# A change to a kernel

A Trainium2 kernel in raw Bass. Each change is traced through the code before it is run; then its result is given, and at the end why.

## The inputs

From the reference program:

~~~python
kernel_name = 'mk_audio_tower_d1_tok_audfeat768_r4_3a4d3a'
~~~

The reference program's inputs, by name, type and shape:

~~~text
x: float32 [8, 750, 192]
L0_tok_w_dw: float32 [192, 1, 7]
L0_tok_b_dw: float32 [192]
L0_tok_w_pw: float32 [192, 192, 1]
L0_tok_b_pw: float32 [192]
L0_tok_gamma: float32 [192]
L0_tok_beta: float32 [192]
L0_attn_w_qkv: float32 [192, 768]
L0_attn_temp: float32 [12, 1]
L0_attn_w_out: float32 [768, 192]
L0_attn_b_out: float32 [192]
L0_ffn_g1: float32 [192]
L0_ffn_b1: float32 [192]
L0_ffn_g2: float32 [192]
L0_ffn_b2: float32 [192]
L0_ffn_Wr: float32 [192]
L0_ffn_br: float32 []
L0_ffn_Wq: float32 [192, 192]
L0_ffn_bq: float32 [192]
L0_ffn_Wk: float32 [192, 192]
L0_ffn_bk: float32 [192]
L0_ffn_Wv: float32 [192, 192]
L0_ffn_bv: float32 [192]
L0_ffn_Wo: float32 [192, 192]
L0_ffn_bo: float32 [192]
L0_ffn_Wm: float32 [192, 192]
L0_ffn_bm: float32 [192]
L0_ffn_W1: float32 [192, 768]
L0_ffn_bf1: float32 [768]
L0_ffn_W2: float32 [768, 192]
L0_ffn_bf2: float32 [192]
~~~

## The kernel

This version passes the check below. Parts that the changes do not touch are left out, as marked.

~~~python
import concourse.bass as bass
from concourse import mybir
from contextlib import ExitStack
B, S, D, K = 8, 750, 192, 7
N = S // 2
P, T = 125, 3
C, CT = 96, 2
H1, IT = 12, 6
KF = N // 2 + 1
KL = D // 2 + 1
DV = D + 2
NE = N + 1
SEL = int(round(0.15 * N))
Q = 64
EPS = 1e-5
class Signal:
    def __init__(self, sem, per_batch):
        self.sem, self.per_batch = sem, per_batch
    def of(self, b, j=None):
        return self.sem, b * self.per_batch + (self.per_batch if j is None else j)
    def before(self, b, j=None):
        j = self.per_batch if j is None else j
        return self.sem, b * self.per_batch + (j - self.per_batch)
def audio_tower(nc, dram, out):
    fp32, bf16, fp32r = mybir.dt.float32, mybir.dt.bfloat16, mybir.dt.float32r
    ALU, ACT, AX = mybir.AluOpType, mybir.ActivationFunctionType, mybir.AxisListType
    with ExitStack() as ctx:
        def sb(name, shape, dt=fp32):
            return ctx.enter_context(nc.sbuf_tensor(name, shape, dt))
        def signal(name, per_batch=1):
            return Signal(ctx.enter_context(nc.semaphore(name)), per_batch)
        x_in = sb("x_in", [C, CT, S + 6])
        w_dw = sb("w_dw_sb", [C, CT, K + 1])
        w_pw = sb("w_pw_sb", [C + 1, CT, D])
        dft_n = sb("dft_n_sb", [P, T, 2 * KF])
        dft_d = sb("dft_d_sb", [C, 2, CT, KL])
        ident = sb("ident_sb", [128, 128])
        rows = sb("rows_sb", [P, 8, D])
        w_qkv = sb("w_qkv_sb", [C, 2, CT, IT * 128], fp32r)
        temp = sb("temp_sb", [128, IT])
        head_mask = sb("head_mask_sb", [128, IT, 32])
        low_rows = sb("low_rows_sb", [128, 1])
        head_sel = sb("head_sel_sb", [128, IT, 128], fp32r)
        w_out = sb("w_out_sb", [128, IT, D])
        w_k = sb("w_k_sb", [C, 2, CT, D], fp32r)
        b_k = sb("b_k_sb", [C, CT])
        w_v = sb("w_v_sb", [C + 1, 2, CT, DV], fp32r)
        w_q = sb("w_q_sb", [C + 1, CT, D])
        w_o = sb("w_o_sb", [C + 1, CT, D])
        w_m = sb("w_m_sb", [C + 1, CT, D])
        w_mp = sb("w_mp", [C + 1, 2, CT, D], fp32r)
        q_mask = sb("q_mask_sb", [C, 2])
        parity = sb("parity_sb", [C, 2])
        pair = sb("pair_sb", [128, 32])
        fold = sb("fold_sb", [128, Q])
        later = sb("later_sb", [P, P])
        slot = sb("slot_sb", [Q, 1])
        w_1 = sb("w_1_sb", [C, 2, CT, IT * 128], fp32r)
        b_1 = sb("b_1_sb", [128, IT])
        w_2 = sb("w_2_sb", [128, IT, D])
        half3 = sb("half3", [P, 2, T])
        ones = sb("ones", [P, C])
        ones_bf = sb("ones_bf", [P, Q], bf16)
        res = sb("res", [P, T, D])
        res_q = sb("res_q", [P, T, D])
        zed = sb("zed", [P, T, D])
        n2T = sb("n2T", [C, 2, CT, NE], fp32r)
        dw = sb("dw", [C + 1, CT, S])
        even = sb("even", [P, T, D])
        pooled_h = sb("pooled_h", [P, T, D])
        scratch = sb("scratch", [128, 2, CT * NE])
        fc = scratch[0:C, 0].rearrange("c (t n) -> c t n", n=NE)
        fs = scratch[0:C, 1].rearrange("c (t n) -> c t n", n=NE)
        sines = even[:, :, 0:KL]
        xh = even
        xhT = sb("xhT", [C, 2, CT, NE], fp32r)
        def norm_buffers(n):
            return (sb(f"st{n}", [P, T, 6]), sb(f"ag{n}", [P, T, 2]), sb(f"ve{n}", [P, T]), sb(f"rs{n}", [P, T]),
                    sb(f"gate{n}", [1, 1]))
        ln1, ln2, ln3, ln5 = (norm_buffers(n) for n in (1, 2, 3, 5))
        w_s = sb("w_s", [128, IT, NE])
        w_sq = sb("w_sq", [128, IT, NE])
        nrm = sb("nrm", [128, IT])
        rnrm = sb("rnrm", [128, IT])
        rhead = sb("rhead", [128, IT, 32])
# ... lines 86 to 98 left out
        nT = sb("nT", [C + 1, 2, CT, NE], fp32r)
# ... lines 100 to 116 left out
        head_sel32 = probs[:, :, 0:128]
        w_k32 = kT[:].rearrange("c t n -> c (t n)")[:, 0:CT * D].rearrange("c (t d) -> c t d", d=D)
        w_v32 = v[0:C + 1].rearrange("c t n -> c (t n)")[:, 0:CT * (D + 1)].rearrange("c (t d) -> c t d", d=D + 1)
        probsT = sb("probsT", [P, IT, T, 128])
        spreader = sb("spreader", [128, IT, 32])
        cx0 = sb("cx0", [C, CT, Q])
        cx1 = sb("cx1", [C, CT, Q])
        cxT = sb("cxT", [C + 1, CT, Q])
        att = sb("att", [Q, D])
        w_qkv32 = probsT[0:C].rearrange("c j t q -> c (j t q)")[:, 0:CT * IT * 128].rearrange("c (t i) -> c t i", t=CT)
        w_1_32 = w_qkv32
        n2 = sb("n2", [P, T, D])
        h2 = sb("h2", [P, T, D])
        table_hint = sb("table_hint", [1, 1])
        gelu = sb("gelu", [128, IT, NE])
        res_f = sb("res_f", [P, T, D])
        y_out = res_f
        xb = ctx.enter_context(nc.psum_tensor("xb", [128, 2, 512], fp32))
        yb = ctx.enter_context(nc.psum_tensor("yb", [128, 2, 512], fp32))
        zb = ctx.enter_context(nc.psum_tensor("zb", [128, 4, 512], fp32))
        taps_in = signal("taps_in", 16)
        first_in = signal("first_in", 16)
        x_ready = signal("x_ready", 16)
        dft_in = signal("dft_in", 16)
        norm_in = signal("norm_in", 16)
# ... lines 142 to 146 left out
        pads, highs, lows = signal("pads"), signal("highs"), signal("lows")
# ... lines 148 to 155 left out
        xh_done, xhT_ready, xhT_high, xhT_done = signal("xh_done", T), signal("xhT_ready"), signal("xhT_high", CT), signal("xhT_done", CT)
# ... lines 157 to 180 left out
        ql_ready, qmax_done, prob_done = signal("ql_ready", CT), signal("qmax_done", IT), signal("prob_done", IT)
        prT_ready, prT_done = signal("prT_ready", IT), signal("prT_done", IT)
        pv_ready, rsum_done, spreader_done = signal("pv_ready"), signal("rsum_done"), signal("spreader_done")
        rsT_ready, cx0_done, cx1_done, cxT_done = signal("rsT_ready"), signal("cx0_done"), signal("cx1_done"), signal("cxT_done")
        ao_ready, att_done = signal("ao_ready"), signal("att_done")
        mix_ready, h2_done = signal("mix_ready", 2), signal("h2_done", 2)
        hz_done, h12_done = signal("hz_done"), signal("h12_done")
        bn5, ag5, ve5, rs5 = signal("bn5"), signal("ag5"), signal("ve5"), signal("rs5")
        n2t_done, n2_done = signal("n2t_done", T), signal("n2_done", T)
        n2T_ready, n2T_high, n2T_done = signal("n2T_ready"), signal("n2T_high"), signal("n2T_done")
        w1_ready, gelu_done = signal("w1_ready", IT), signal("gelu_done", IT)
        w2_ready, y_done, stored = signal("w2_ready", 2), signal("y_done", 2), signal("stored", 16)
        block = ctx.enter_context(nc.Block())
        def tok(t):
            return slice(P * t, P * (t + 1))
        def chan(c):
            return slice(C * c, C * (c + 1))
        def pieces(dst, name, cols=slice(None)):
            dst = dst if isinstance(dst, bass.AP) else dst[:]
            n = dst.shape[0]
            cut = n - n % 16
            src = dram[name]
            return [(dst[r0:r1, cols], src[r0:r1, cols]) for r0, r1 in ((0, cut), (cut, n)) if r1 > r0]
# ... lines 204 to 208 left out
                 + pieces(rows, "rows", slice(2, 8)))
        rests = [x for dst, name in (
            (w_out, "w_out"), (w_k32, "w_k"), (w_v32, "w_v"), (w_m, "w_m"), (w_2, "w_2"), (w_q, "w_q"), (w_o, "w_o"),
            (b_k, "b_k"), (q_mask, "q_mask"), (parity, "parity"), (pair, "pair"), (fold, "fold"), (later, "later"), (slot, "slot"), (b_1, "b_1"),
            (nsT[C:C + 1, 0, :], "ones_q"), (cxT[C:C + 1, 0, :], "ones_q2")) for x in pieces(dst, name)]
        PADS, WEIGHTS = 6, 5
        FILLS, SELECTORS = 5, 6
        FIRST, DFT, NORM, QKV, HEAD, REST = (16 * len(x) for x in (firsts, dfts, norms, qkvs, heads, rests))
        def split_parts(k):
            weight, parts = ((w_qkv32, w_qkv), (w_1_32, w_1), (w_k32, w_k), (w_v32, w_v), (w_m[:], w_mp))[k]
            return weight, parts[:, 0, :, 0:weight.shape[-1]], parts[:, 1, :, 0:weight.shape[-1]]
        def pipeline(eng, step):
            step(0, None, None, 1)
            step(1, 0, None, 2)
            step(2, 1, 0, 3)
            with eng.Fori(3, B - 1) as i:
                step(i, i - 1, i - 2, i + 1)
            step(B - 1, B - 2, B - 3, None)
            step(None, B - 1, B - 2, None)
            step(None, None, B - 1, None)
        def frames(t):
            return xb[0:P, t] if t < 2 else zb[0:P, 3]
        def score_bank(j):
            return (zb[:, 0], zb[:, 1], yb[:, 0], yb[:, 1], zb[:, 0], zb[:, 1])[j]
        def first(b):
            return isinstance(b, int) and b == 0
        def ends(b):
            return isinstance(b, int) and b == B - 1
        @block.sync
        def _(sp):
            sp.dma_start(w_dw[:], dram["w_dw"]).then_inc(taps_in.sem, 16)
            sp.dma_start(x_in[:], dram["x"][0]).then_inc(x_ready.sem, 16)
            for dst, src in firsts:
                sp.dma_start(dst, src).then_inc(first_in.sem, 16)
            for dst, src in dfts:
                sp.dma_start(dst, src).then_inc(dft_in.sem, 16)
            for dst, src in norms:
                sp.dma_start(dst, src).then_inc(norm_in.sem, 16)
            for dst, src in qkvs:
                sp.dma_start(dst, src).then_inc(qkv_in.sem, 16)
            for dst, src in heads:
                sp.dma_start(dst, src).then_inc(head_in.sem, 16)
            def load(b):
                sp.wait_ge(*dw_done.before(b))
                sp.dma_start(x_in[:], dram["x"][b]).then_inc(x_ready.sem, 16)
            load(1)
            for dst, src in rests:
                sp.dma_start(dst, src).then_inc(rest_in.sem, 16)
            sp.wait_ge(lows.sem, 1)
            sp.dma_start(w_qkv32, dram["w_1"]).then_inc(w_1_in.sem, 16)
            def store(b):
                done, ring = y_done.of(b)[1], stored.before(b)[1]
                if not first(b):
                    done, ring = (v if isinstance(v, int) else sp.snap(v) for v in (done, ring))
                    sp.wait_ge(stored.sem, ring)
                sp.wait_ge(y_done.sem, done)
                sp.wait_ge(first_in.sem, FIRST)
                sp.dma_start(out[b].rearrange("(t p) d -> p t d", p=P), y_out[:]).then_inc(stored.sem, 16)
            load(2)
            load(3)
            load(4)
            store(0)
            with sp.Fori(3, B - 2) as i:
                load(i + 2)
                store(i - 2)
            store(B - 4)
            for b in range(B - 3, B - 1):
                store(b)
            for k, (t0, t1) in enumerate(((0, 2), (2, 3))):
                sp.wait_ge(*y_done.of(B - 1, k + 1))
                sp.dma_start(out[B - 1].rearrange("(t p) d -> p t d", p=P)[:, t0:t1], y_out[:, t0:t1, :]).then_inc(stored.sem, 16)
            sp.wait_ge(stored.sem, 16 * B + 16)
        @block.vector
        def _(dve):
# ... lines 283 to 287 left out
            def stats(src, buffers, bn):
                for t in range(T):
                    ins = dve.bn_stats(buffers[0][:, t, :], src[:, t, :])
                ins.then_inc(bn.sem, 1)
# ... lines 292 to 298 left out
            def plus_eps(buffers, ve):
                dve.tensor_scalar(buffers[2][:], buffers[1][:, :, 1], EPS, None, ALU.add).then_inc(ve.sem, 1)
# ... lines 301 to 333 left out
            def split_low(k):
                weight, high, low = split_parts(k)
                dve.wait_ge(highs.sem, 1 if k == 0 else WEIGHTS)
                dve.tensor_tensor(low, weight, high, ALU.subtract).then_inc(lows.sem, 1)
# ... lines 338 to 358 left out
            def spectrum_center(b):
                aggregate(b, ln1, bn1, ag1)
                plus_eps(ln1, ve1)
                for t in range(T):
                    dve.scalar_tensor_tensor(out=res[:, t, :], in0=res[:, t, :], scalar=ln1[1][:, t, 0:1], in1=rows[:, 0, :],
                                             op0=ALU.subtract, op1=ALU.mult).then_inc(lnt_done.sem, 1)
            def spectrum_norm(b):
                dve.wait_ge(*rs1.of(b))
# ... lines 367 to 372 left out
                aggregate(b, ln2, bn2, ag2)
                plus_eps(ln2, ve2)
            def second_norm(b):
                dve.wait_ge(*rs2.of(b))
                if not first(b):
                    dve.wait_ge(*xhT_ready.before(b))
                for t in range(T):
                    dve.tensor_scalar(xh[:, t, :], res[:, t, :], ln2[1][:, t, 0:1], ln2[3][:, t:t + 1],
                                      ALU.subtract, ALU.mult).then_inc(xh_done.sem, 1)
            def front_input(b):
                for c in range(CT):
                    dve.wait_ge(*xhT_high.of(b, c + 1))
                    dve.tensor_tensor(xhT[:, 1, c, 0:N], xb[0:C, c, 0:N], xhT[:, 0, c, 0:N], ALU.subtract).then_inc(xhT_done.sem, 1)
            def token_norms(b):
                if first(b):
                    dve.wait_ge(head_in.sem, HEAD)
                    dve.tensor_tensor(head_mask[:], head_mask[:], temp[:].unsqueeze(2).to_broadcast([128, IT, 32]), ALU.mult)
                dve.wait_ge(*sq_done.of(b))
                dve.tensor_scalar(nrm[:], nrm[:], 1e-24, None, ALU.max).then_inc(rn1.sem, 1)
                dve.wait_ge(*rn1.of(b))
                dve.reciprocal(rnrm[:], nrm[:]).then_inc(rn2.sem, 1)
                dve.wait_ge(*rn2.of(b))
                dve.tensor_tensor(rhead[:], head_mask[:], rnrm[:].unsqueeze(2).to_broadcast([128, IT, 32]), ALU.mult)\
                   .then_inc(rhead_done.sem, 1)
            def token_max(b):
                dve.wait_ge(*lg_ready.of(b))
                dve.tensor_reduce(lgm[:, 0:1], xb[:, 0, 0:N], AX.X, ALU.max, negate=True).then_inc(lmax_done.sem, 1)
            def token_softmax(b):
                dve.wait_ge(*lexp_done.of(b))
# ... lines 402 to 405 left out
                dve.wait_ge(*pi_steps.of(b, 2))
                dve.reciprocal(pi[:, N:NE], lgm[:, 3:4]).then_inc(pi_steps.sem, 1)
                dve.wait_ge(*pi_steps.of(b, 4))
                dve.tensor_copy(pi_high[:], pi[:]).then_inc(pi_steps.sem, 1)
# ... lines 410 to 414 left out
            def token_products(b, j0, j1):
                for j in range(j0, j1):
                    dve.wait_ge(*pib_ready.of(b, j + 1))
                    dve.tensor_tensor(u[:, j, :], w_s[:, j, :], xb[:, j % 2, 0:NE], ALU.mult).then_inc(u_done.sem, 1)
                    if j > 0:
                        dots_of(b, j - 1)
                if j1 == IT:
                    dots_of(b, IT - 1)
            def dots_of(b, j):
                dve.wait_ge(*u_done.of(b, j + 1))
                dve.tensor_tensor_reduce(out=junk[:, j % 2, 0:N], in0=u[:, j, 0:N], in1=w_s[:, j, 0:N], scale=1.0, scalar=0.0,
                                         op0=ALU.mult, op1=ALU.add, accum_out=dots[:, j:j + 1]).then_inc(dots_done.sem, 1)
# ... lines 427 to 455 left out
            def third_norm_end(b):
                dve.wait_ge(*rs3.of(b))
                for t in range(T):
                    dve.wait_ge(*nrt_done.of(b, t + 1))
                    dve.scalar_tensor_tensor(out=nr[:, t, 0:D], in0=nr[:, t, 0:D], scalar=rs34[:, 1, t:t + 1], in1=rows[:, 4, :],
                                             op0=ALU.mult, op1=ALU.add).then_inc(nr_done.sem, 1)
            def block_input(b):
                if not first(b):
                    dve.wait_ge(*h2_done.before(b))
                for t in range(T):
                    dve.tensor_scalar(zed[:, t, :], res[:, t, :], ln3[1][:, t, 0:1], rs34[:, 0, t:t + 1],
                                      ALU.subtract, ALU.mult).then_inc(z_done.sem, 1)
            def pooled_row(b):
                dve.wait_ge(*pwm_high.of(b))
                dve.tensor_tensor(w_mp[C:C + 1, 1, 1, :], w_m[C:C + 1, 1, :], w_mp[C:C + 1, 0, 1, :], ALU.subtract)\
                   .then_inc(pwm_low.sem, 1)
            def routed_input(b):
                dve.wait_ge(*nT_high.of(b))
                dve.tensor_tensor(nT[0:C, 1, :, 0:N], zb[0:C, 0:2, 0:N], nT[0:C, 0, :, 0:N], ALU.subtract).then_inc(nT_done.sem, 1)
            def score_row(b):
                dve.wait_ge(*sc_row_high.of(b))
                dve.tensor_tensor(nT[C:C + 1, 1, 1, 0:N], zb[C:C + 1, 2, 0:N], nT[C:C + 1, 0, 1, 0:N], ALU.subtract)\
                   .then_inc(sc_row_done.sem, 1)
            def scores(b):
                dve.wait_ge(*sexp_done.of(b))
                dve.tensor_scalar(sexp[:], sexp[:], 1.0, None, ALU.add).then_inc(sc_steps.sem, 1)
                dve.wait_ge(*sc_steps.of(b, 1))
                dve.reciprocal(nr[:, :, D], sexp[:]).then_inc(sc_steps.sem, 1)
# ... lines 484 to 507 left out
            def pooled_columns(b):
                dve.wait_ge(*pl_turned.of(b))
                if not first(b):
                    dve.wait_ge(*pwm_ready.before(b))
                dve.tensor_copy(pl[:], zb[0:C, 1, 2 * D:2 * D + CT]).then_inc(pl_done.sem, 1)
            def slots(b):
                dve.wait_ge(*rk_ready.of(b))
                if not first(b):
                    dve.wait_ge(*mix_ready.before(b))
                dve.tensor_scalar(putT[:, 0:N], zb[0:Q, 3, 0:N], slot[:], None, ALU.is_equal).then_inc(putT_done.sem, 1)
# ... lines 518 to 525 left out
            def attention_max(b, j):
                dve.wait_ge(*ql_ready.of(b, 1 + j // 3))
                if j == 0 and not first(b):
                    dve.wait_ge(*prob_done.before(b))
                dve.tensor_reduce(nmax[:, j:j + 1], score_bank(j)[:, 0:N], AX.X, ALU.max, negate=True).then_inc(qmax_done.sem, 1)
# ... lines 531 to 549 left out
            def attention_out(b):
                dve.wait_ge(*ao_ready.of(b))
                dve.wait_ge(*ms_done.of(b))
                if not first(b):
                    dve.wait_ge(*mix_ready.before(b))
                dve.tensor_tensor(att[:], zb[0:Q, 1, 0:D], msel[:], ALU.subtract).then_inc(att_done.sem, 1)
            def fifth_norm(b):
                if not first(b):
# ... lines 558 to 567 left out
                if not first(b):
                    dve.wait_ge(*n2T_ready.before(b))
                for t in range(T):
                    dve.scalar_tensor_tensor(out=n2[:, t, :], in0=h2[:, t, :], scalar=ln5[1][:, t, 0:1], in1=rows[:, 5, :],
                                             op0=ALU.subtract, op1=ALU.mult).then_inc(n2t_done.sem, 1)
            def fifth_norm_end(b):
                dve.wait_ge(*rs5.of(b))
                for t in range(T):
                    dve.wait_ge(*n2t_done.of(b, t + 1))
                    dve.scalar_tensor_tensor(out=n2[:, t, :], in0=n2[:, t, :], scalar=ln5[3][:, t:t + 1], in1=rows[:, 6, :],
                                             op0=ALU.mult, op1=ALU.add).then_inc(n2_done.sem, 1)
            def forward_input(b):
                dve.wait_ge(*n2T_high.of(b))
                dve.tensor_tensor(n2T[:, 1, :, 0:N], zb[0:C, 0:2, 0:N], n2T[:, 0, :, 0:N], ALU.subtract).then_inc(n2T_done.sem, 1)
            def result(b, i):
                if i == 0:
                    dve.wait_ge(*h12_done.of(b))
                t0, t1 = ((0, 2), (2, 3))[i]
                dve.wait_ge(*w2_ready.of(b, i + 1))
                src = yb[0:P, i, 0:D * (t1 - t0)].rearrange("p (t d) -> p t d", d=D) if not ends(b) else zb[0:P, t0:t1, 0:D]
                dve.tensor_tensor(y_out[:, t0:t1, :], src,
                                  res_f[:, t0:t1, :], ALU.add).then_inc(y_done.sem, 1)
            def step(p, q, r, w):
# ... lines 591 to 665 left out
                if last and middle and not front:
                    result(r, 1)
                if front:
                    third_norm_end(p)
            depthwise_first()
            pipeline(dve, step)
        @block.gpsimd
        def _(pool):
            pool.memset(half3[:], -0.5).then_inc(consts.sem, 1)
            for tokens in (xhT, n2T, nT):
                pool.memset(tokens[:, :, :, N:NE].bitcast(fp32), 0.0).then_inc(pads.sem, 1)
            pool.memset(w_v[:, :, :, D + 1:DV].bitcast(fp32), 0.0).then_inc(pads.sem, 1)
            pool.wait_ge(pads.sem, 4)
            pool.memset(nT[C:C + 1, 0, 0, 0:N].bitcast(fp32), 1.0).then_inc(pads.sem, 1)
            pool.wait_ge(pads.sem, 5)
            pool.memset(nT[C:C + 1, 1, 0, 0:N].bitcast(fp32), 0.0).then_inc(pads.sem, 1)
            pool.wait_ge(pads.sem, PADS)
            def power(b, out_, in_, ve, rs):
                pool.wait_ge(*ve.of(b))
                pool.tensor_tensor(out_[:], in_[:], half3[:] if len(in_.shape) == 3 else half3[:, 0, :], ALU.pow).then_inc(rs.sem, 1)
            def step(p, q, r, w):
                if p is not None:
                    power(p, ln1[3], ln1[2], ve1, rs1)
                if p is not None:
                    power(p, ln2[3], ln2[2], ve2, rs2)
                if p is not None:
                    if first(p):
                        pool.wait_ge(head_in.sem, HEAD)
                    pool.wait_ge(*xh_done.of(p))
                    pool.tensor_tensor(res[:], res[:], rows[:, 2:3, :].to_broadcast([P, T, D]), ALU.add).then_inc(hb_done.sem, 1)
                if q is not None:
                    power(q, ln5[3], ln5[2], ve5, rs5)
                if p is not None:
                    power(p, rs34, ve34, ve3, rs3)
                if q is not None:
                    pool.wait_ge(*h2_done.of(q))
                    pool.wait_ge(*hz_done.of(q))
                    if not first(q):
                        pool.wait_ge(*stored.before(q))
                    pool.tensor_tensor(res_f[:], res_q[:], h2[:], ALU.add).then_inc(h12_done.sem, 1)
                if p is not None:
                    pool.wait_ge(*h1_done.of(p))
                    if not first(p):
                        pool.wait_ge(*h12_done.before(p))
                    pool.tensor_tensor(res_q[:], res[:], rows[:, 7:8, :].to_broadcast([P, T, D]), ALU.add).then_inc(hz_done.sem, 1)
            pipeline(pool, step)
        @block.scalar
        def _(act):
            def relu(b):
                if not first(b):
                    act.wait_ge(*xhT_ready.before(b))
                for t in range(T):
                    act.wait_ge(*pw_ready.of(b, t + 1))
                    src = frames(t)
                    act.activation(even[:, t, :], src[:, 0:D], ACT.Relu).then_inc(relu_done.sem, 1)
            def split_high(k):
                weight, high, _ = split_parts(k)
                act.activation(high, weight, ACT.Copy).then_inc(highs.sem, 1)
            def spectrum_parts(b):
                act.wait_ge(*fa_ready.of(b))
# ... lines 726 to 729 left out
                act.activation(fc[:, :, KF:N], xb[0:C, :, KF - 1:0:-1], ACT.Copy)
                act.activation(fs[:, :, KF:N], xb[0:C, :, 2 * KF - 1:KF:-1], ACT.Copy, scale=-1.0).then_inc(fcs_done.sem, 1)
            def spectrum_sines(b):
                act.wait_ge(*y_ready.of(b, 1))
                act.activation(sines, xb[0:P, 1, 0:T * KL].rearrange("p (t l) -> p t l", l=KL), ACT.Copy).then_inc(sines_done.sem, 1)
            def front_input(b):
                act.wait_ge(*xhT_ready.of(b))
                if first(b):
                    act.wait_ge(pads.sem, PADS)
                else:
                    act.wait_ge(*qkv_ready.before(b))
                for c in range(CT):
                    act.activation(xhT[:, 0, c, 0:N], xb[0:C, c, 0:N], ACT.Copy).then_inc(xhT_high.sem, 1)
                if first(b):
                    act.wait_ge(consts.sem, FILLS)
            def squares(b, j):
                act.wait_ge(*qkv_ready.of(b, j + 1))
                if j == 0 and not first(b):
                    act.wait_ge(*dots_done.before(b))
                    act.wait_ge(*o_ready.before(b))
                act.activation(w_s[:, j, 0:N], xb[:, j % 2, 0:N], ACT.Copy)
                act.activation(w_sq[:, j, 0:N], xb[:, j % 2, 0:N], ACT.Square, accum_out=nrm[:, j:j + 1]).then_inc(sq_done.sem, 1)
            def token_exp(b):
                act.wait_ge(*lmax_done.of(b))
                act.activation(lg[:, 0:N], xb[:, 0, 0:N], ACT.Exp, bias=lgm[:, 0:1], accum_out=lgm[:, 1:2]).then_inc(lexp_done.sem, 1)
            def scaled_weights(b):
                if first(b):
# ... lines 757 to 761 left out
            def routed_input(b):
# ... lines 763 to 765 left out
                else:
                    act.wait_ge(pads.sem, PADS)
                    act.wait_ge(lows.sem, WEIGHTS)
                act.activation(nT[0:C, 0, :, 0:N], zb[0:C, 0:2, 0:N], ACT.Copy).then_inc(nT_high.sem, 1)
            def keys_values(b):
                act.wait_ge(*k_ready.of(b))
# ... lines 772 to 782 left out
                for k, (t0, t1) in enumerate(((0, 2), (2, 3))):
                    src = zb[0:P, k, 0:DV * (t1 - t0)].rearrange("p (t d) -> p t d", d=DV)
                    act.activation(v[:, t0:t1, :], src[:, :, 0:D], ACT.Copy).then_inc(v_done.sem, 1)
            def score_row(b):
                act.wait_ge(*less_done.of(b))
                act.activation(nT[C:C + 1, 0, 1, 0:N], zb[C:C + 1, 2, 0:N], ACT.Copy).then_inc(sc_row_high.sem, 1)
            def pooled_row(b):
                act.wait_ge(*pwm_ready.of(b))
                if not first(b):
                    act.wait_ge(*pwm_low.before(b))
                act.activation(w_m[C:C + 1, 1, :], zb[0:1, 1, 64:64 + D], ACT.Copy).then_inc(pwm_done.sem, 1)
                act.wait_ge(*pwm_done.of(b))
                act.activation(w_mp[C:C + 1, 0, 1, :], w_m[C:C + 1, 1, :], ACT.Copy).then_inc(pwm_high.sem, 1)
            def slots(b):
                act.wait_ge(*put_ready.of(b))
                act.activation(put[:], zb[0:P, 0, 0:T * Q].rearrange("p (t q) -> p t q", q=Q), ACT.Copy).then_inc(put_done.sem, 1)
            def selected(b):
                act.wait_ge(*ns_ready.of(b))
                act.activation(nsT[0:C, 0, :], zb[0:C, 3, 0:Q], ACT.Copy)
                act.activation(nsT[:, 1, :], zb[0:C + 1, 3, Q:2 * Q], ACT.Copy).then_inc(ns_done.sem, 1)
            def selected_mix(b):
                act.wait_ge(*ms_ready.of(b))
                if not first(b):
                    act.wait_ge(*att_done.before(b))
                act.activation(msel[:], zb[0:Q, 1, 0:D], ACT.Copy).then_inc(ms_done.sem, 1)
            def exponentials(b, j):
                act.wait_ge(*qmax_done.of(b, j + 1))
                if j == 0 and first(b):
                    act.wait_ge(pads.sem, PADS)
                    act.wait_ge(lows.sem, WEIGHTS)
                elif j == 0:
# ... lines 814 to 817 left out
            def turned(b, j):
                act.wait_ge(*prT_ready.of(b, j + 1))
                act.activation(probsT[:, j, :, :], zb[0:P, 2 + j % 2, 0:T * 128].rearrange("p (t q) -> p t q", q=128),
                               ACT.Copy).then_inc(prT_done.sem, 1)
            def context(b):
                act.wait_ge(*pv_ready.of(b))
                if not first(b):
                    act.wait_ge(*cx1_done.before(b))
                even_rows = zb[0:C, 0, 0:4 * Q].rearrange("c (k a q) -> c k a q", k=CT, a=2)[:, :, 0, :]
                act.activation(cx0[:], even_rows, ACT.Copy, scale=parity[:, 0:1]).then_inc(cx0_done.sem, 1)
            def forward_input(b):
                act.wait_ge(*n2T_ready.of(b))
                if first(b):
                    act.wait_ge(pads.sem, PADS)
                else:
                    act.wait_ge(*w1_ready.before(b))
                act.activation(n2T[:, 0, :, 0:N], zb[0:C, 0:2, 0:N], ACT.Copy).then_inc(n2T_high.sem, 1)
            def gelus(b, j):
                act.wait_ge(*w1_ready.of(b, j + 1))
                if j == 0 and not first(b):
                    act.wait_ge(*w2_ready.before(b))
                act.activation(gelu[:, j, 0:N], yb[:, j % 2, 0:N], ACT.Gelu, bias=b_1[:, j:j + 1]).then_inc(gelu_done.sem, 1)
            def step(p, q, r, w):
                front, middle, last = p is not None, q is not None, r is not None
                if front:
                    relu(p)
# ... lines 844 to 902 left out
            pipeline(act, step)
        @block.tensor
        def _(pe):
            mm = pe.matmul
            def transposes(src, dst):
                for c in range(CT):
                    for t in range(T):
                        ins = pe.transpose(dst[0:C, c, tok(t)], src[:, t, chan(c)], ident[0:P, 0:P])
                return ins
            pe.wait_ge(first_in.sem, FIRST)
            def split_product(o, a, b, start, stop):
                for k, l in ((0, 0), (0, 1), (1, 0)):
                    ins = mm(o, a[:, k], b[:, l], start=start and k + l == 0, stop=stop and k == 1)
                return ins
            def pointwise(b, q):
                if not first(b):
                    pe.wait_ge(*dw_done.of(b))
                    pe.wait_ge(*h1_done.before(b))
                for t in range(T):
                    if first(b):
                        if t < T - 1:
                            pe.wait_ge(dw_part.sem, CT * K * (t + 1))
                        else:
                            pe.wait_ge(*dw_done.of(b))
                    if t == 2 and q is not None and not first(q):
                        pe.wait_ge(*h2_done.before(q))
                    bank = frames(t)
                    for e in range(2):
                        f0 = 2 * P * t + e
                        o = bank[:, D * e:D * e + D]
                        mm(o, dw[0:C + 1, 0, f0:f0 + 2 * P - 1:2], w_pw[:, 0, :], start=True, stop=False)
                        ins = mm(o, dw[0:C, 1, f0:f0 + 2 * P - 1:2], w_pw[0:C, 1, :], start=False, stop=True)
                    ins.then_inc(pw_ready.sem, 1)
# ... lines 936 to 945 left out
                for r, f in ((1, fs), (0, fc)):
                    for t in range(T):
                        for c in range(CT):
                            ins = mm(xb[0:P, r, KL * t:KL * t + KL], f[:, c, tok(t)], dft_d[:, r, c, :], start=(c == 0), stop=(c == 1))
                    ins.then_inc(y_ready.sem, 1)
            def front_input(b):
                if first(b):
                    pe.wait_ge(norm_in.sem, NORM)
                pe.wait_ge(*xh_done.of(b))
                transposes(xh, xb).then_inc(xhT_ready.sem, 1)
            def qkv(b, j):
                if j == 0:
                    if first(b):
                        pe.wait_ge(pads.sem, PADS)
                        pe.wait_ge(lows.sem, 1)
                if j >= 2:
                    pe.wait_ge(*sq_done.of(b, j - 1))
                for c in range(CT):
                    if j == 0:
                        pe.wait_ge(*xhT_done.of(b, c + 1))
                    ins = split_product(xb[:, j % 2, 0:NE], w_qkv[:, :, c, 128 * j:128 * j + 128], xhT[:, :, c, :], c == 0, c == 1)
                ins.then_inc(qkv_ready.sem, 1)
            def token_logits(b):
                pe.wait_ge(*rhead_done.of(b))
                for j in range(IT):
                    g = j % 4
                    ins = mm(xb[32 * g:32 * g + 32, 0, 0:N], rhead[:, j, :], w_sq[:, j, 0:N], start=(j < 4), stop=(j + 4 >= IT))
                ins.then_inc(lg_ready.sem, 1)
            def spread(b, j):
                if j == 0:
# ... lines 976 to 978 left out
                if j >= 2:
                    pe.wait_ge(*u_done.of(b, j - 1))
                mm(xb[:, j % 2, 0:NE], head_sel[:, j, :], pi_parts[:], start=True, stop=True).then_inc(pib_ready.sem, 1)
            def token_out(b):
                pe.wait_ge(*woa_done.of(b))
# ... lines 984 to 990 left out
            def routed_input(b):
                pe.wait_ge(*nr_done.of(b))
                if not first(b):
                    pe.wait_ge(*n2T_done.before(b))
                transposes(nr, zb).then_inc(nT_ready.sem, 1)
            def keys_values(b, p):
                if first(b):
                    pe.wait_ge(pads.sem, PADS)
                    pe.wait_ge(lows.sem, WEIGHTS)
                pe.wait_ge(*nT_done.of(b))
# ... lines 1001 to 1014 left out
            def score_sums(b):
                pe.wait_ge(*kT_done.of(b))
                pe.wait_ge(*sc_steps.of(b))
                for t in range(T):
                    ins = pe.transpose(zb[0:P, 2, tok(t)], nr[:, t, D:D + 1].to_broadcast([P, P]), ident[0:P, 0:P])
                ins.then_inc(sb_ready.sem, 1)
            def pooled_sums(b):
                pe.wait_ge(*v_done.of(b))
                for t in range(T):
                    ins = mm(zb[0:1, 1, 0:D + 2], nr[:, t, D:D + 1], nr[:, t, :], start=(t == 0), stop=(t == T - 1))
                ins.then_inc(pl_ready.sem, 1)
            def pooled_columns(b):
                pe.wait_ge(*pl_steps.of(b))
                for c in range(CT):
                    ins = mm(zb[0:C, 1, 2 * D + c:2 * D + c + 1], pl_row[:, chan(c)], ones[0:1, 0:1], start=True, stop=True)
                ins.then_inc(pl_turned.sem, 1)
            def pooled_row(b):
                pe.wait_ge(*pl_done.of(b))
                for c in range(CT):
                    ins = mm(zb[0:1, 1, 64:64 + D], pl[:, c:c + 1], w_m[0:C, c, :], start=(c == 0), stop=(c == 1))
                ins.then_inc(pwm_ready.sem, 1)
            def ranks(b):
                pe.wait_ge(*less_done.of(b))
                for t in range(T):
                    ins = mm(zb[0:Q, 3, 0:N], ones_bf[:], less[:, t, 0:N], start=(t == 0), stop=(t == T - 1))
                ins.then_inc(rk_ready.sem, 1)
            def slots(b):
                pe.wait_ge(*putT_done.of(b))
                for t in range(T):
                    ins = mm(zb[0:P, 0, Q * t:Q * t + Q], putT[:, tok(t)], ident[0:Q, 0:Q], start=True, stop=True)
                ins.then_inc(put_ready.sem, 1)
# ... lines 1046 to 1094 left out
            def context(b):
                pe.wait_ge(*spreader_done.of(b))
                for c in range(CT):
                    ins = mm(zb[0:C, 1, 4 * Q + Q * c:5 * Q + Q * c], spreader[:, 3 * c:3 * c + 3, :].rearrange("p j d -> p (j d)"),
                             fold[:], start=True, stop=True)
                ins.then_inc(rsT_ready.sem, 1)
            def attention_out(b):
                pe.wait_ge(*cxT_done.of(b))
                mm(zb[0:Q, 1, 0:D], cxT[:, 0, :], w_o[:, 0, :], start=True, stop=False)
                mm(zb[0:Q, 1, 0:D], cxT[0:C, 1, :], w_o[0:C, 1, :], start=False, stop=True).then_inc(ao_ready.sem, 1)
            def mixed(b, t):
                if t == 0:
                    pe.wait_ge(*pwm_low.of(b))
                for c in range(CT):
                    split_product(zb[0:P, 2 + t // 2, D * (t % 2):D * (t % 2) + D], nT[:, :, c, tok(t)], w_mp[:, :, c, :], c == 0, False)
            def replaced(b, t):
                if t == 0:
                    pe.wait_ge(*att_done.of(b))
                ins = mm(zb[0:P, 2 + t // 2, D * (t % 2):D * (t % 2) + D], putT[:, tok(t)], att[:], start=False, stop=True)
                if t:
                    ins.then_inc(mix_ready.sem, 1)
            def forward_input(b):
                pe.wait_ge(*n2_done.of(b))
                transposes(n2, zb).then_inc(n2T_ready.sem, 1)
            def forward_up(b, j):
                if j == 0:
                    pe.wait_ge(*n2T_done.of(b))
                    if first(b):
                        pe.wait_ge(lows.sem, WEIGHTS)
                        pe.wait_ge(*prob_done.of(b))
                    else:
                        pe.wait_ge(*y_done.before(b))
                if j >= 2:
                    pe.wait_ge(*gelu_done.of(b, j - 1))
                for c in range(CT):
                    ins = split_product(yb[:, j % 2, 0:NE], w_1[:, :, c, 128 * j:128 * j + 128], n2T[:, :, c, :], c == 0, c == 1)
                ins.then_inc(w1_ready.sem, 1)
            def forward_down(b, t, j, q=None):
                if t == 0:
                    if j == 0 and q is not None:
                        pe.wait_ge(*prob_done.of(q))
                    if j == 0 and first(b):
                        pe.wait_ge(rest_in.sem, REST)
                    pe.wait_ge(*gelu_done.of(b, j + 1))
                o = zb[0:P, t, 0:D] if ends(b) else yb[0:P, t // 2, D * (t % 2):D * (t % 2) + D]
                ins = mm(o, gelu[:, j, tok(t)], w_2[:, j, :], start=(j == 0), stop=(j == IT - 1))
                if t and j == IT - 1:
                    ins.then_inc(w2_ready.sem, 1)
# ... lines 1143 to 1248 left out
            pipeline(pe, step)
def kernel(**inputs):
    import numpy as np
    import concourse.bacc as bacc
    from concourse.bass_utils import run_bass_kernel_spmd as run
    f = np.float32
    a = {k: np.asarray(v) for k, v in inputs.items()}
    def tiles(w, p):
        return np.ascontiguousarray(w.reshape(-1, p, w.shape[-1]).transpose(1, 0, 2))
    def with_row(w, row):
        extra = np.stack([row, np.zeros_like(row)])[None]
        return np.concatenate([tiles(w, C), extra], 0)
    x = np.zeros((B, CT, C, S + 6), f)
    x[:, :, :, 3:3 + S] = a["x"].transpose(0, 2, 1).reshape(B, CT, C, S)
    n, k, d = np.arange(N), np.arange(KF), np.arange(D)
    turn_n = 2 * np.pi * ((n[:, None] * k) % N) / N
    turn_d = 2 * np.pi * ((d[:, None] * np.arange(KL)) % D) / D
    p128, q = np.arange(128), np.arange(Q)
    head = 2 * np.arange(IT)[None, :] + (p128 // 64)[:, None]
# ... lines 1268 to 1272 left out
    data = {
        "x": np.ascontiguousarray(x.transpose(0, 2, 1, 3)),
        "w_dw": tiles(np.concatenate([a["L0_tok_w_dw"][:, 0], a["L0_tok_b_dw"][:, None]], 1), C),
        "w_pw": with_row(a["L0_tok_w_pw"][:, :, 0].T, a["L0_tok_b_pw"]),
        "ones_row": np.ones((1, S), f),
        "dft_n": tiles(np.concatenate([np.cos(turn_n), np.sin(turn_n)], 1), P).astype(f),
        "dft_d": np.stack([tiles(np.cos(turn_d), C), tiles(-np.sin(turn_d), C)], 1).astype(f),
        "rows": np.broadcast_to(np.stack([a["L0_tok_gamma"], a["L0_tok_beta"], a["L0_attn_b_out"], a["L0_ffn_g1"], a["L0_ffn_b1"],
                                          a["L0_ffn_g2"], a["L0_ffn_b2"], a["L0_ffn_bf2"]]), (P, 8, D)),
        "ident": np.eye(128, dtype=f),
        "w_qkv": tiles(a["L0_attn_w_qkv"], C),
        "temp": a["L0_attn_temp"][:, 0][head],
        "head_mask": mask,
        "head_sel": sel.reshape(128, IT, 128),
        "low_rows": -(p128[:, None] % 8 // 4 == 1).astype(f),
        "w_out": tiles(a["L0_attn_w_out"], 128),
        "w_k": tiles(a["L0_ffn_Wk"], C),
        "b_k": a["L0_ffn_bk"].reshape(CT, C).T,
        "w_v": with_row(np.concatenate([a["L0_ffn_Wv"], a["L0_ffn_Wr"][:, None]], 1),
                        np.concatenate([a["L0_ffn_bv"], a["L0_ffn_br"].reshape(1)])),
        "w_q": with_row(a["L0_ffn_Wq"], a["L0_ffn_bq"]),
        "w_o": with_row(a["L0_ffn_Wo"], a["L0_ffn_bo"]),
        "w_m": with_row(a["L0_ffn_Wm"], a["L0_ffn_bm"]),
        "q_mask": 0.25 * (np.arange(C)[:, None] // 16 % 2 == np.arange(2)).astype(f),
        "parity": (np.arange(C)[:, None] // 16 % 2 == np.arange(2)).astype(f),
        "pair": (p128[:, None] // 64 == np.arange(32) // 16).astype(f),
        "fold": (p128[:, None] % 64 == q).astype(f),
        "later": np.triu(np.ones((P, P), f), 1),
        "slot": np.where(q < SEL, q, -1).astype(f)[:, None],
        "w_1": tiles(a["L0_ffn_W1"], C),
        "b_1": a["L0_ffn_bf1"].reshape(IT, 128).T,
        "w_2": tiles(a["L0_ffn_W2"], 128),
        "ones_q": np.ones((1, Q), f), "ones_q2": np.ones((1, Q), f),
    }
    nc = bacc.Bacc("TRN2", target_bir_lowering=False, num_devices=1, dynamic_dma_scratch_size=4096)
    arrays, dram = {}, {}
    for name, value in data.items():
        value = np.ascontiguousarray(value)
        assert value.dtype == f, name
        arrays[f"in_{name}"] = value
        dram[name] = nc.dram_tensor(f"in_{name}", value.shape, mybir.dt.float32, kind="ExternalInput").ap()
    out = nc.dram_tensor("out_0", (B, N, D), mybir.dt.float32, kind="ExternalOutput").ap()
# ... lines 1315 to 1318 left out
~~~

## The check

Each version is built for the chip and then run in the instruction-level simulator with its race detector on. The run must end, and the outputs must be finite and agree with the reference within bounds. A version can fail by a data race, a semaphore race, a deadlock, NaN or inf, wrong values, a read of memory that it has not written, or a refusal by the build. The simulator fills memory that was never written with NaN and refuses most reads of bytes that still belong to an earlier tile.

## Change 1, to the kernel above

~~~diff
--- before.py
+++ after.py
@@ -36,7 +36,7 @@
         dft_d = sb("dft_d_sb", [C, 2, CT, KL])
         ident = sb("ident_sb", [128, 128])
         rows = sb("rows_sb", [P, 8, D])
-        w_qkv = sb("w_qkv_sb", [C, 2, CT, IT * 128], fp32r)
+        w_qkv = sb("w_qkv_sb", [128, 4, IT * 128], fp32r)
         temp = sb("temp_sb", [128, IT])
         head_mask = sb("head_mask_sb", [128, IT, 32])
         low_rows = sb("low_rows_sb", [128, 1])
@@ -55,7 +55,7 @@
         fold = sb("fold_sb", [128, Q])
         later = sb("later_sb", [P, P])
         slot = sb("slot_sb", [Q, 1])
-        w_1 = sb("w_1_sb", [C, 2, CT, IT * 128], fp32r)
+        w_1 = sb("w_1_sb", [128, 4, IT * 128], fp32r)
         b_1 = sb("b_1_sb", [128, IT])
         w_2 = sb("w_2_sb", [128, IT, D])
         half3 = sb("half3", [P, 2, T])
@@ -64,7 +64,7 @@
         res = sb("res", [P, T, D])
         res_q = sb("res_q", [P, T, D])
         zed = sb("zed", [P, T, D])
-        n2T = sb("n2T", [C, 2, CT, NE], fp32r)
+        n2T = sb("n2T", [128, 3, NE], fp32r)
         dw = sb("dw", [C + 1, CT, S])
         even = sb("even", [P, T, D])
         pooled_h = sb("pooled_h", [P, T, D])
@@ -73,7 +73,7 @@
         fs = scratch[0:C, 1].rearrange("c (t n) -> c t n", n=NE)
         sines = even[:, :, 0:KL]
         xh = even
-        xhT = sb("xhT", [C, 2, CT, NE], fp32r)
+        xhT = sb("xhT", [128, 3, NE], fp32r)
         def norm_buffers(n):
             return (sb(f"st{n}", [P, T, 6]), sb(f"ag{n}", [P, T, 2]), sb(f"ve{n}", [P, T]), sb(f"rs{n}", [P, T]),
                     sb(f"gate{n}", [1, 1]))
@@ -123,12 +123,12 @@
         cx1 = sb("cx1", [C, CT, Q])
         cxT = sb("cxT", [C + 1, CT, Q])
         att = sb("att", [Q, D])
-        w_qkv32 = probsT[0:C].rearrange("c j t q -> c (j t q)")[:, 0:CT * IT * 128].rearrange("c (t i) -> c t i", t=CT)
-        w_1_32 = w_qkv32
         n2 = sb("n2", [P, T, D])
         h2 = sb("h2", [P, T, D])
         table_hint = sb("table_hint", [1, 1])
         gelu = sb("gelu", [128, IT, NE])
+        w_qkv32 = gelu[:].rearrange("c j n -> c (j n)")[:, 0:2 * IT * 128].rearrange("c (t i) -> c t i", t=2)
+        w_1_32 = w_qkv32
         res_f = sb("res_f", [P, T, D])
         y_out = res_f
         xb = ctx.enter_context(nc.psum_tensor("xb", [128, 2, 512], fp32))
@@ -187,7 +187,7 @@
         hz_done, h12_done = signal("hz_done"), signal("h12_done")
         bn5, ag5, ve5, rs5 = signal("bn5"), signal("ag5"), signal("ve5"), signal("rs5")
         n2t_done, n2_done = signal("n2t_done", T), signal("n2_done", T)
-        n2T_ready, n2T_high, n2T_done = signal("n2T_ready"), signal("n2T_high"), signal("n2T_done")
+        n2T_ready, n2T_high, n2T_done = signal("n2T_ready"), signal("n2T_high"), signal("n2T_done", CT)
         w1_ready, gelu_done = signal("w1_ready", IT), signal("gelu_done", IT)
         w2_ready, y_done, stored = signal("w2_ready", 2), signal("y_done", 2), signal("stored", 16)
         block = ctx.enter_context(nc.Block())
@@ -215,7 +215,10 @@
         FILLS, SELECTORS = 5, 6
         FIRST, DFT, NORM, QKV, HEAD, REST = (16 * len(x) for x in (firsts, dfts, norms, qkvs, heads, rests))
         def split_parts(k):
-            weight, parts = ((w_qkv32, w_qkv), (w_1_32, w_1), (w_k32, w_k), (w_v32, w_v), (w_m[:], w_mp))[k]
+            if k < 2:
+                parts = (w_qkv, w_1)[k]
+                return w_qkv32, parts[:, 0:2, :], parts[:, 2:4, :]
+            weight, parts = ((w_k32, w_k), (w_v32, w_v), (w_m[:], w_mp))[k - 2]
             return weight, parts[:, 0, :, 0:weight.shape[-1]], parts[:, 1, :, 0:weight.shape[-1]]
         def pipeline(eng, step):
             step(0, None, None, 1)
@@ -379,10 +382,14 @@
                 for t in range(T):
                     dve.tensor_scalar(xh[:, t, :], res[:, t, :], ln2[1][:, t, 0:1], ln2[3][:, t:t + 1],
                                       ALU.subtract, ALU.mult).then_inc(xh_done.sem, 1)
+            def stacked_low(c, parts, bank):
+                if c == 0:
+                    return dve.tensor_tensor(parts[:, 2, 0:N], bank[:, 0, 0:N], parts[:, 0, 0:N], ALU.subtract)
+                return dve.tensor_tensor(parts[64:128, 1, 0:N], bank[64:128, 1, 0:N], parts[64:128, 1, 0:N], ALU.subtract)
             def front_input(b):
                 for c in range(CT):
                     dve.wait_ge(*xhT_high.of(b, c + 1))
-                    dve.tensor_tensor(xhT[:, 1, c, 0:N], xb[0:C, c, 0:N], xhT[:, 0, c, 0:N], ALU.subtract).then_inc(xhT_done.sem, 1)
+                    stacked_low(c, xhT, xb).then_inc(xhT_done.sem, 1)
             def token_norms(b):
                 if first(b):
                     dve.wait_ge(head_in.sem, HEAD)
@@ -578,7 +585,8 @@
                                              op0=ALU.mult, op1=ALU.add).then_inc(n2_done.sem, 1)
             def forward_input(b):
                 dve.wait_ge(*n2T_high.of(b))
-                dve.tensor_tensor(n2T[:, 1, :, 0:N], zb[0:C, 0:2, 0:N], n2T[:, 0, :, 0:N], ALU.subtract).then_inc(n2T_done.sem, 1)
+                for c in range(CT):
+                    stacked_low(c, n2T, zb).then_inc(n2T_done.sem, 1)
             def result(b, i):
                 if i == 0:
                     dve.wait_ge(*h12_done.of(b))
@@ -672,8 +680,9 @@
         @block.gpsimd
         def _(pool):
             pool.memset(half3[:], -0.5).then_inc(consts.sem, 1)
-            for tokens in (xhT, n2T, nT):
-                pool.memset(tokens[:, :, :, N:NE].bitcast(fp32), 0.0).then_inc(pads.sem, 1)
+            for tokens in (xhT, n2T):
+                pool.memset(tokens[:, :, N:NE].bitcast(fp32), 0.0).then_inc(pads.sem, 1)
+            pool.memset(nT[:, :, :, N:NE].bitcast(fp32), 0.0).then_inc(pads.sem, 1)
             pool.memset(w_v[:, :, :, D + 1:DV].bitcast(fp32), 0.0).then_inc(pads.sem, 1)
             pool.wait_ge(pads.sem, 4)
             pool.memset(nT[C:C + 1, 0, 0, 0:N].bitcast(fp32), 1.0).then_inc(pads.sem, 1)
@@ -739,7 +748,7 @@
                 else:
                     act.wait_ge(*qkv_ready.before(b))
                 for c in range(CT):
-                    act.activation(xhT[:, 0, c, 0:N], xb[0:C, c, 0:N], ACT.Copy).then_inc(xhT_high.sem, 1)
+                    act.activation(xhT[:, c, 0:N], xb[:, c, 0:N], ACT.Copy).then_inc(xhT_high.sem, 1)
                 if first(b):
                     act.wait_ge(consts.sem, FILLS)
             def squares(b, j):
@@ -831,7 +840,7 @@
                     act.wait_ge(pads.sem, PADS)
                 else:
                     act.wait_ge(*w1_ready.before(b))
-                act.activation(n2T[:, 0, :, 0:N], zb[0:C, 0:2, 0:N], ACT.Copy).then_inc(n2T_high.sem, 1)
+                act.activation(n2T[:, 0:2, 0:N], zb[:, 0:2, 0:N], ACT.Copy).then_inc(n2T_high.sem, 1)
             def gelus(b, j):
                 act.wait_ge(*w1_ready.of(b, j + 1))
                 if j == 0 and not first(b):
@@ -909,11 +918,27 @@
                     for t in range(T):
                         ins = pe.transpose(dst[0:C, c, tok(t)], src[:, t, chan(c)], ident[0:P, 0:P])
                 return ins
+            def stacked_transposes(src, dst):
+                for t in range(T):
+                    pe.transpose(dst[0:128, 0, tok(t)], src[:, t, 0:128], ident[0:P, 0:P])
+                for t in range(T):
+                    for r in (0, 64):
+                        ins = mm(dst[r:r + 64, 1, tok(t)], src[:, t, 128:D], ident[0:P, 0:P], start=True, stop=True)
+                return ins
             pe.wait_ge(first_in.sem, FIRST)
             def split_product(o, a, b, start, stop):
                 for k, l in ((0, 0), (0, 1), (1, 0)):
                     ins = mm(o, a[:, k], b[:, l], start=start and k + l == 0, stop=stop and k == 1)
                 return ins
+            def stacked_highs(o, w, j, x):
+                cols = slice(128 * j, 128 * j + 128)
+                mm(o, w[:, 0, cols], x[:, 0, :], start=True, stop=False)
+                mm(o, w[:, 2, cols], x[:, 0, :], start=False, stop=False)
+                mm(o, w[0:64, 3, cols], x[0:64, 1, :], start=False, stop=False)
+            def stacked_lows(o, w, j, x):
+                cols = slice(128 * j, 128 * j + 128)
+                mm(o, w[:, 1, cols], x[:, 1, :], start=False, stop=False)
+                return mm(o, w[:, 0, cols], x[:, 2, :], start=False, stop=True)
             def pointwise(b, q):
                 if not first(b):
                     pe.wait_ge(*dw_done.of(b))
@@ -952,7 +977,7 @@
                 if first(b):
                     pe.wait_ge(norm_in.sem, NORM)
                 pe.wait_ge(*xh_done.of(b))
-                transposes(xh, xb).then_inc(xhT_ready.sem, 1)
+                stacked_transposes(xh, xb).then_inc(xhT_ready.sem, 1)
             def qkv(b, j):
                 if j == 0:
                     if first(b):
@@ -960,10 +985,12 @@
                         pe.wait_ge(lows.sem, 1)
                 if j >= 2:
                     pe.wait_ge(*sq_done.of(b, j - 1))
-                for c in range(CT):
-                    if j == 0:
-                        pe.wait_ge(*xhT_done.of(b, c + 1))
-                    ins = split_product(xb[:, j % 2, 0:NE], w_qkv[:, :, c, 128 * j:128 * j + 128], xhT[:, :, c, :], c == 0, c == 1)
+                if j == 0:
+                    pe.wait_ge(*xhT_high.of(b))
+                stacked_highs(xb[:, j % 2, 0:NE], w_qkv, j, xhT)
+                if j == 0:
+                    pe.wait_ge(*xhT_done.of(b))
+                ins = stacked_lows(xb[:, j % 2, 0:NE], w_qkv, j, xhT)
                 ins.then_inc(qkv_ready.sem, 1)
             def token_logits(b):
                 pe.wait_ge(*rhead_done.of(b))
@@ -1115,7 +1142,7 @@
                     ins.then_inc(mix_ready.sem, 1)
             def forward_input(b):
                 pe.wait_ge(*n2_done.of(b))
-                transposes(n2, zb).then_inc(n2T_ready.sem, 1)
+                stacked_transposes(n2, zb).then_inc(n2T_ready.sem, 1)
             def forward_up(b, j):
                 if j == 0:
                     pe.wait_ge(*n2T_done.of(b))
@@ -1126,8 +1153,8 @@
                         pe.wait_ge(*y_done.before(b))
                 if j >= 2:
                     pe.wait_ge(*gelu_done.of(b, j - 1))
-                for c in range(CT):
-                    ins = split_product(yb[:, j % 2, 0:NE], w_1[:, :, c, 128 * j:128 * j + 128], n2T[:, :, c, :], c == 0, c == 1)
+                stacked_highs(yb[:, j % 2, 0:NE], w_1, j, n2T)
+                ins = stacked_lows(yb[:, j % 2, 0:NE], w_1, j, n2T)
                 ins.then_inc(w1_ready.sem, 1)
             def forward_down(b, t, j, q=None):
                 if t == 0:
@@ -1255,6 +1282,8 @@
     a = {k: np.asarray(v) for k, v in inputs.items()}
     def tiles(w, p):
         return np.ascontiguousarray(w.reshape(-1, p, w.shape[-1]).transpose(1, 0, 2))
+    def stacked(w):
+        return np.stack([w[0:128], np.concatenate([w[128:], w[128:]])], 1)
     def with_row(w, row):
         extra = np.stack([row, np.zeros_like(row)])[None]
         return np.concatenate([tiles(w, C), extra], 0)
@@ -1280,7 +1309,7 @@
         "rows": np.broadcast_to(np.stack([a["L0_tok_gamma"], a["L0_tok_beta"], a["L0_attn_b_out"], a["L0_ffn_g1"], a["L0_ffn_b1"],
                                           a["L0_ffn_g2"], a["L0_ffn_b2"], a["L0_ffn_bf2"]]), (P, 8, D)),
         "ident": np.eye(128, dtype=f),
-        "w_qkv": tiles(a["L0_attn_w_qkv"], C),
+        "w_qkv": stacked(a["L0_attn_w_qkv"]),
         "temp": a["L0_attn_temp"][:, 0][head],
         "head_mask": mask,
         "head_sel": sel.reshape(128, IT, 128),
@@ -1299,7 +1328,7 @@
         "fold": (p128[:, None] % 64 == q).astype(f),
         "later": np.triu(np.ones((P, P), f), 1),
         "slot": np.where(q < SEL, q, -1).astype(f)[:, None],
-        "w_1": tiles(a["L0_ffn_W1"], C),
+        "w_1": stacked(a["L0_ffn_W1"]),
         "b_1": a["L0_ffn_bf1"].reshape(IT, 128).T,
         "w_2": tiles(a["L0_ffn_W2"], 128),
         "ones_q": np.ones((1, Q), f), "ones_q2": np.ones((1, Q), f),
~~~

### Trace

1. Hunks in order.
   - `w_qkv` and `w_1` become [128, 4, 768]. `n2T` and `xhT` become [128, 3, 376].
   - The fp32 staging `w_qkv32`/`w_1_32` moves from `probsT` to `gelu`.
   - `n2T_done` counts CT = 2 per batch.
   - `split_parts` handles k < 2 separately.
   - On the vector engine, `stacked_low` serves `front_input` and `forward_input`.
   - The pool pads are rewritten for the 3-D tiles.
   - On the scalar engine, the high copies cover 128 partitions.
   - On the tensor engine, `stacked_transposes`, `stacked_highs` and `stacked_lows` are new. `qkv` waits on `xhT_high`, then on `xhT_done`; `forward_up` uses the same helpers.
   - On the host, `stacked` rearranges `w_qkv` and `w_1`.

2. Is the algebra complete? `stacked` gives [128, 2, 768]: slot 0 holds channels 0..127, slot 1 holds channels 128..191 twice. After the split, w slots 0,1 are highs and 2,3 are lows. For x, slot 0 is the high of 0..127, slot 2 its low, and slot 1 holds the high of 128..191 on rows 0:64 and their low on rows 64:128. The five products are w0·x0, w2·x0, w3[0:64]·x1[0:64], w1·x1 and w0·x2. Those are high·high, low·high and high·low for both channel groups, the same three terms as `split_product`. The `start` is on the first and the `stop` on the last, so the sum is right.

3. Are the transposes legal and complete? `pe.transpose(dst[0:128, 0, tok(t)], src[:, t, 0:128], ...)` fills bank 0, columns 0..374, for t = 0, 1, 2. The `mm` with lhsT [125, 64] and the identity [125, 125] gives [64, 125] on partitions 0:64 and 64:128 of bank 1. Each has `start=True` and nothing accumulates, so clearing bits does no harm. The returned `ins` is the last matmul; the Trainium skill's TensorE page says matmuls complete in program order, so `xhT_ready` covers them all.

4. Is anything read unwritten? Slots 0 and 1 of x get columns 0:375 on all 128 partitions from the activations. Slot 2 comes from `stacked_low(0, ...)`. Column 375 of all three slots comes from `tokens[:, :, N:NE]`, and `PADS` is waited on. The pads still sum to 6: xhT, n2T, nT and w_v give 4, then two rows.

5. Is the staging safe in `gelu`? It needs 2·768 = 1536 of 2256 floats per partition. The w_1 load waits `lows.sem >= 1`, which follows the high and low split of k = 0. The first `gelus(0, 0)` write follows `w1_ready`, and the first `forward_up` waits `lows.sem, WEIGHTS`, after both splits. The qkvs list itself is in left-out lines. `pieces` on 128 rows yields one piece, with the second filtered by `r1 > r0`, and the `QKV` constant follows the list length.

6. Does the size fit? `w_qkv` keeps 12288 bytes per partition, `xhT` and `n2T` drop from 6016 to 4512, and nothing else grows.

7. Operand rules. `stacked_low` takes one PSUM input and one SBUF input. Its c = 1 form starts all operands at partition 64 and writes in place with equal patterns. The K = 64 matmul uses rows 0:64 of both operands. No refusal appears here.

8. `n2T_done` with two per batch: `of(b)` is 2b + 2, and `before(b)` in `routed_input` is 2b. The vector engine makes two increments each batch. `forward_up` waits for the full count before it writes `yb`, while the lows are read from `zb`. These agree.

9. Now `qkv`, j = 0. Who else is using `xb` bank 0 when `stacked_highs(xb[:, 0, 0:NE], ...)` starts? The line before it is `pe.wait_ge(*xhT_high.of(b))`, value 2b + 2, incremented only by the two scalar copies. The vector engine's `stacked_low(0, xhT, xb)` reads `bank[:, 0, 0:N]` after `xhT_high >= 2b + 1`. So for b = 1, the vector read may begin once the count is 3, and the PE write once it is 4. The PE write does not depend on the completion of that vector read. The old loop waited `xhT_done.of(b, 1)` before the first write into bank 0; that wait now stands after `stacked_highs`.

10. Might another printed line order the two? For b = 0, `pe.wait_ge(lows.sem, 1)` is also met by the vector engine. Where `split_low(0)` sits relative to `front_input(0)` lies in the left-out `step`, so batch 0 may or may not be ordered. For b ≥ 1 that wait is skipped, by `if first(b)`. The interleaving in the PE's `step` is left out too, and an unrelated wait there could in principle help, but the printed waits do not. `sq_done` applies only from j = 2.

11. What does the overlap do? The first matmul, with `start=True`, overwrites bank 0 on all 128 partitions, while the vector engine subtracts the high part from the transposed value there. The low slot would then take product values. The PSUM page also states that a TensorE write and a VectorE read of one bank × quadrant at once is a collision, and asks for semaphores per bank. This is an unordered write against a read of the same bytes.

12. Remaining places. `stacked_highs` reads x1 on rows 0:64 only, while the vector engine rewrites rows 64:128, so that early read is disjoint. x0 is only read on both sides. For j = 1, the write into bank 1 comes after `xhT_done.of(b)`, which the PE passed at j = 0. The next batch's scalar rewrite of `xhT` waits `qkv_ready.before(b)`.

13. Weighing: the algebra, staging, pads and counts hold. The one fault is the early start on `xb` bank 0, which overwrites the transposed frames before the vector engine is known to have read them. The detector should report that as a data race before any value comparison. The only doubt is the left-out `step` of the tensor and vector engines.

Verdict before the run: it fails with a data race (chance of passing: 6 in 100).

### Result

The version failed with a data race.

~~~text
PsumBankConflict: PSUM bank conflict (core 0): PE WRITE(xb) and the earlier DVE READ(xb) both use PSUM bank 0, partitions 0-31, and nothing orders them: the earlier instruction is DVE instruction #86 and engine PE is only synchronized with DVE instructions through #85.
Prior Instruction I-305 : DVE TensorTensor wait:S[xhT_high]>=1 out=[dt.float32r@xhT_set+752:[[1128, 128], [1, 375]]] in=[dt.float32@xb_set:[[1024, 128], [1, 375]], dt.float32r@xhT_set:[[1128, 128], [1, 375]]] op=AluOpType.subtract  update:S[xhT_done]++1
Current Instruction I-2522 :  PE Matmult wait:S[xhT_high]>=2 out=[dt.float32@xb_set:[[1024, 128], [1, 376]]] in=[dt.float32r@xhT_set:[[1128, 128], [1, 376]], dt.float32r@w_qkv_sb_set:[[3072, 128], [1, 128]]] start_tensor_calc=True stop_tensor_calc=False tile_size=(128, 128) tile_position=(0, 0) 
~~~

## Trying a fix

Step 9 found it: `xhT_high` at 2 lets I-2522 overwrite `xb` bank 0 while I-305, DVE instruction 86, may still read it. For batch 0 DVE is known only through 85. The repair must count that read's `xhT_done` increment before `stacked_highs`.

~~~diff
--- before.py
+++ after.py
@@ -988,4 +988,5 @@
                 if j == 0:
                     pe.wait_ge(*xhT_high.of(b))
+                    pe.wait_ge(*xhT_done.of(b, 1))
                 stacked_highs(xb[:, j % 2, 0:NE], w_qkv, j, xhT)
                 if j == 0:
~~~

The value 2b + 1 of `xhT_done` covers the vector read of bank 0, and `xhT_high` still covers both scalar copies. The second subtraction touches only bank 1 and rows 64:128, which the early products leave alone. No count or size changes, and no cycle appears, since DVE needs only `xhT_high`. The remaining risk is a fault hidden behind this one, likely around the `gelu` staging or left-out uses of the banks. Chance of passing: 86 in 100.

The patched version passed the check.

The run confirms that the added wait removes the reported conflict and that no other fault stops the simulator run; the patched version was not run on a chip. It cures the fault. It gives up overlapping `stacked_highs` with the bank 0 subtraction, but keeps the overlap with the second.

## Why change 1 failed

The rule is the one in the Trainium skill's PSUM page: guard PSUM by bank and quadrant. Before the change, `xhT_done.of(b, c + 1)` stood before each `split_product` at j = 0, so it guarded the bank as well as the operand. That page says the hardware does not arbitrate, so an overlap on a chip would raise an error and spoil data. Whether timing makes them overlap was not run.

The trace in hindsight. The forecast of the trace was right, and step 9 decided it: the counts 3 and 4 that it derives for batch 1 correspond to 1 and 2 in batch 0. Step 10 left batch 0 open because `step` is left out; the run closes that, since the wait on `lows.sem` did not order the read. Step 5 rested in part on the left-out qkvs list, and nothing in the results contradicts it. Step 12's claim that rows 0:64 and rows 64:128 are disjoint agrees with the patched version, which still lets those two accesses overlap.

To carry over. When a matmul group is reordered to start on operands that are ready earlier, check which other engine may still read or write the PSUM bank it writes: the removed wait may have guarded that bank as well as the operand.
